# A change to a kernel

A Trainium2 kernel in raw Bass. Each change is traced through the code before it is run; then its result is given, and at the end why.

## The inputs

From the reference program:

~~~python
kernel_name = 'mk_adaln_d1_jaxref_r8_b235f4'
_drawn_inputs = setup_inputs
def setup_inputs(seed: int=0):
    np.random.seed(seed)
    _w = jnp.asarray
    def _L0_attn_setup():
        import jax, jax.numpy as jnp
        import numpy as np
        DIM = 128
        HEADS = 16
        DIM_HEAD = 64
        key = jax.random.key(seed)
        ks = jax.random.split(key, 6)
        inner = HEADS * DIM_HEAD
        s = lambda fan_in: 1.0 / np.sqrt(fan_in)
        return {'x': jax.random.normal(ks[0], (4, 512, DIM), dtype=jnp.float32), 'W_qkv': jax.random.normal(ks[1], (DIM, inner * 3), dtype=jnp.float32) * s(DIM), 'W_f': jax.random.normal(ks[2], (DIM_HEAD, DIM_HEAD), dtype=jnp.float32) * s(DIM_HEAD), 'b_f': jax.random.normal(ks[3], (DIM_HEAD,), dtype=jnp.float32) * 0.01, 'W_out': jax.random.normal(ks[4], (inner, DIM), dtype=jnp.float32) * s(inner), 'b_out': jax.random.normal(ks[5], (DIM,), dtype=jnp.float32) * 0.01}
    _L0_attn_in = _L0_attn_setup()
    def _L0_ffn_setup():
        import jax, jax.numpy as jnp
        import numpy as np
        D_MODEL = 128
        D_FFN = 256
        N_EXPERTS = 8
        TOP_K = 2
        B, S = (2, 256)
        LN_EPS = 1e-05
        key = jax.random.key(seed)
        ks = jax.random.split(key, 6)
        scale = 0.02
        x = jax.random.normal(ks[0], (B, S, D_MODEL), dtype=jnp.float32)
        w_router = jax.random.normal(ks[1], (N_EXPERTS, D_MODEL), dtype=jnp.float32) * scale
        w_gate = jax.random.normal(ks[2], (N_EXPERTS, D_FFN, D_MODEL), dtype=jnp.float32) * scale
        w_up = jax.random.normal(ks[3], (N_EXPERTS, D_FFN, D_MODEL), dtype=jnp.float32) * scale
        w_down = jax.random.normal(ks[4], (N_EXPERTS, D_MODEL, D_FFN), dtype=jnp.float32) * scale
        ln_gamma = jnp.ones((D_MODEL,), dtype=jnp.float32)
        ln_beta = jnp.zeros((D_MODEL,), dtype=jnp.float32)
        return {'x': x, 'w_router': w_router, 'w_gate': w_gate, 'w_up': w_up, 'w_down': w_down, 'ln_gamma': ln_gamma, 'ln_beta': ln_beta}
    _L0_ffn_in = _L0_ffn_setup()
    _L0_c = _w((lambda *s: np.random.randn(*s).astype(np.float32) * 0.05)(4, 128))
    _L0_wmod = _w((lambda *s: np.random.randn(*s).astype(np.float32) * 0.05)(128, 6 * 128) * 128 ** (-0.5))
    _d = {'L0_attn_x': _L0_attn_in['x'], 'L0_attn_W_qkv': _L0_attn_in['W_qkv'], 'L0_attn_W_f': _L0_attn_in['W_f'], 'L0_attn_b_f': _L0_attn_in['b_f'], 'L0_attn_W_out': _L0_attn_in['W_out'], 'L0_attn_b_out': _L0_attn_in['b_out'], 'L0_ffn_w_router': _L0_ffn_in['w_router'], 'L0_ffn_w_gate': _L0_ffn_in['w_gate'], 'L0_ffn_w_up': _L0_ffn_in['w_up'], 'L0_ffn_w_down': _L0_ffn_in['w_down'], 'L0_ffn_ln_gamma': _L0_ffn_in['ln_gamma'], 'L0_ffn_ln_beta': _L0_ffn_in['ln_beta'], 'L0_c': _L0_c, 'L0_wmod': _L0_wmod}
    _x0 = _d['L0_attn_x']
    _d['L0_attn_x'] = jax.random.normal(jax.random.fold_in(jax.random.key(seed), 1), (4, 1024, 128), dtype=_x0.dtype)
    del _x0
    return _d
def setup_inputs(seed=0):
    import zlib
    import numpy as np
    out = dict(_drawn_inputs(seed))
    spreads = {'L0_ffn_ln_gamma': (1.0, 0.2), 'L0_ffn_ln_beta': (0.0, 0.324)}
    factors = {'L0_attn_W_f': 3.586, 'L0_attn_b_f': 8.0, 'L0_attn_b_out': 4.715}
    for name, (base, spread) in spreads.items():
        noise = np.random.default_rng([zlib.crc32(name.encode()), seed]).standard_normal(out[name].shape)
        drawn = base * np.exp(spread * noise) if base else spread * noise
        out[name] = jnp.asarray(drawn.astype(out[name].dtype))
    for name, factor in factors.items():
        out[name] = (out[name] * factor).astype(out[name].dtype)
    return out
~~~

## The kernel

This version passes the check below. Parts that the changes do not touch are left out, as marked.

~~~python
from contextlib import ExitStack
import concourse.bass as bass
from concourse import mybir
ALU = mybir.AluOpType
ACT = mybir.ActivationFunctionType
F32 = mybir.dt.float32
F32R = mybir.dt.float32r
BF16 = mybir.dt.bfloat16
U32 = mybir.dt.uint32
AX_X = mybir.AxisListType.X
P = 128
def build_block(nc, x, wqkv, wf, bf, wout, bout, wrouter, wgate, wup, wdown, gamma, beta, cond, wmod, out):
    B, N, C = x.shape
    D = wf.shape[0]
    INNER = wout.shape[0]
    H = INNER // D
    E, F, _ = wgate.shape
    T = N // P
    G = T // 4
    NJ = INNER // P
    S = (2 * N + E * (P - 1)) // P
    NQ = (S + 3) // 4
    W = -(-S // 8)
    EPS = 1e-5
    BIG = 3.0e38
    assert C == P and D == 64 and H == 2 * NJ and F == 2 * P and T == 8 and E == 8 and G == 2
    ctx = ExitStack()
    with ctx:
        def sb(name, shape, dt=F32):
            return ctx.enter_context(nc.sbuf_tensor(name, shape, dt))
        def sem(name):
            return ctx.enter_context(nc.semaphore(name))
# ... lines 33 to 40 left out
        before = sb("before", [P, E, E])
        iota_s = sb("iota_s", [P, S, E])
        neg_half = sb("neg_half", [P, T])
        nothing = sb("nothing", [P, 1])
# ... lines 45 to 113 left out
        over = sb("over", [P, E, T])
        n_tiles = sb("n_tiles", [P, E])
        prior = sb("prior", [P, E, E])
# ... lines 117 to 143 left out
        bank = [ctx.enter_context(nc.psum_tensor(f"bank{i}", [P, 512], F32)) for i in range(8)]
        rows_in = nc.dram_tensor("rows_in", [S * P, P], F32, kind="Internal").ap()
        rows_out = nc.dram_tensor("rows_out", [S * P, P], F32, kind="Internal").ap()
# ... lines 147 to 163 left out
        sm = {n: sem(n) for n in names}
        hs_in = [sem(f"hs_in{q}") for q in range(NQ)]
        gathered = [sem(f"gathered{g}") for g in range(G)]
        Z = (0, 1, 4)
        MB = (6, 7, 2, 3)
        FT, HT, YB = 2, 3, 4
        SETUP_JOBS = 2 + 6 + 2 * B + 4 + 4 + E + 4
        def quad(q):
            return range(4 * q, min(4 * q + 4, S))
        block = ctx.enter_context(nc.Block())
        @block.sync
        def _(sp):
# ... lines 176 to 193 left out
            def load_x(b):
                at = bass.ds(b * (N * C), N * C)
                sp.dma_start(x_sb[:, :, :], x_flat[at].rearrange("(t p c) -> p t c", p=P, c=C)
                             ).then_inc(sm["x_in"], 16)
            def load_rows(b, dst):
                sp.wait_ge(sm["scattered"], b * (32 * T) + 32 * T)
                for q in range(NQ):
                    n = len(quad(q))
                    sp.dma_start(dst[:, 4 * q:4 * q + n, :],
                                 rows_in[4 * q * P:(4 * q + n) * P, :].rearrange("(s p) c -> p s c", p=P)
                                 ).then_inc(hs_in[q], 16)
            def store_rows(b):
                for q in range(NQ):
                    n = len(quad(q))
                    sp.wait_ge(sm["y_copied"], b * S + 4 * q + n)
                    sp.dma_start(rows_out[4 * q * P:(4 * q + n) * P, :].rearrange("(s p) c -> p s c", p=P),
                                 y_sb[:, 4 * q:4 * q + n, :]).then_inc(sm["y_stored"], 16)
            def store(b):
                at = bass.ds(b * (N * C), N * C)
                sp.wait_ge(sm["res_ready"], b + 1)
                sp.dma_start(out_flat[at].rearrange("(t p c) -> p t c", p=P, c=C), res[:, :, :]
                             ).then_inc(sm["stored"], 16)
            def load_again(b):
                sp.wait_ge(sm["x_used"], b + 2)
                load_x(b)
            def step(b, prev):
                sp.wait_ge(sm["x2_ready"], prev * G + G)
                load_x(b + 1)
                load_rows(prev, hs)
                load_again(b)
                store_rows(prev)
                store(prev)
# ... lines 226 to 242 left out
        def _(pool):
            n = [0]
            def link(ins):
                n[0] += 1
                ins.then_inc(pool_chain, 1)
                pool.wait_ge(pool_chain, n[0])
# ... lines 249 to 259 left out
            pool.memset(before[:, :, :], 1.0)
            link(pool.memset(iota_e[:, :, :], 0.0))
            def select(ap, compare, fill, base, pattern, per_row):
                link(pool.affine_select(out=ap, in_=ap, compare_op=compare, fill=fill, base=base,
                                        pattern=pattern, channel_multiplier=per_row))
            select(lower_bf[:, :], ALU.is_gt, 0.0, 0, [[1, P]], -1)
            sel_v = sel_f[:, :, :].rearrange("p j (s e) -> p j s e", s=2)
            for base in (0, -32):
                select(sel_v, ALU.not_equal, 1.0, base, [[-2, NJ], [-1, 2], [0, D]], 1)
            for s in range(2):
                select(head_mask[s * D:(s + 1) * D, :, :], ALU.not_equal, 1.0, -s, [[-2, NJ], [1, H]], 0)
            select(before[:, :, :], ALU.is_gt, 0.0, 0, [[1, E], [-1, E]], 0)
            pool.iota(iota_e[:, :, :], [[0, T], [1, E]], base=0, channel_multiplier=0,
                      allow_small_or_imprecise_dtypes=True)
            pool.iota(step128[:, :, :], [[0, E], [P, T]], base=0, channel_multiplier=0,
                      allow_small_or_imprecise_dtypes=True)
            link(pool.iota(iota_s[:, :, :], [[1, S], [0, E]], base=0, channel_multiplier=0,
                           allow_small_or_imprecise_dtypes=True))
            pool.memset(ones_col[:, :], 1.0).then_inc(const_ready, 1)
            def rsqrt(k, b):
                _, _, var_e, rstd, _ = norm_of[k]
                pool.wait_ge(sm[f"var{k}"], b + 1)
                pool.tensor_tensor(rstd[:, :], var_e[:, :], neg_half[:, :], ALU.pow).then_inc(sm[f"rstd{k}"], 1)
            def hold(name, value):
                pool.wait_ge(sm[name], value)
                pool.tensor_tensor(nothing[:, :], nothing[:, :], nothing[:, :], ALU.add).then_inc(held, 1)
            def sum_keys(b, routed=None, combined=None):
                if routed is not None:
                    rsqrt(2, routed)
                for t in range(1, T):
                    if t == 3 and combined is not None:
                        rsqrt(3, combined)
                    if t == 7 and combined is not None:
                        pool.wait_ge(sm["y_modulated"], combined + 1)
                        pool.tensor_tensor(res[:, :, :], y[:, :, :], res[:, :, :], ALU.add
                                           ).then_inc(sm["res_ready"], 1)
                    pool.wait_ge(sm["k_relu"], b * 2 * T + 2 * t + 2)
                    if t >= 2:
                        pool.wait_ge(sm["k_added"], b * (T - 1) + t - 1)
                    pool.tensor_tensor(k_sum[:, :], kf[:, 0, :] if t == 1 else k_sum[:, :], kf[:, t % 2, :],
                                       ALU.add).then_inc(sm["k_added"], 1)
            def scatter(b, end=0):
                if not (isinstance(b, int) and b == 0):
                    pool.wait_ge(held, 2 * B - 3 if end else b * 2)
                hold("route_ready", b + 1)
                for t in range(T):
                    for k in range(2):
                        at = slots_i[:, end, k * T + t:k * T + t + 1]
                        pool.indirect_dma_start(out=rows_in, out_offset=bass.IndirectOffsetOnAxis(at, 0),
                                                in_=h2[:, t, :], in_offset=None).then_inc(sm["scattered"], 16)
            def gather(b, end=0):
                pool.wait_ge(held, 2 * B - 1 if end else (2 * B - 2 if isinstance(b, int) else b * 2 + 1))
                hold("y_stored", b * (16 * NQ) + 16 * NQ)
                for t in range(T):
                    for k, y_k in enumerate((y1, y2)):
                        at = slots_i[:, end, k * T + t:k * T + t + 1]
                        pool.indirect_dma_start(out=y_k[:, t, :], out_offset=None, in_=rows_out,
                                                in_offset=bass.IndirectOffsetOnAxis(at, 0)
                                                ).then_inc(gathered[t // 4], 16)
            rsqrt(1, 0)
            pool.wait_ge(sm["stored"], 16)
            sum_keys(0)
            rsqrt(1, 1)
            sum_keys(1, 0)
            scatter(0)
            with pool.Fori(1, B - 1) as b:
                rsqrt(1, b + 1)
                gather(b - 1)
                sum_keys(b + 1, b, b - 1)
                scatter(b)
            rsqrt(2, B - 1)
            scatter(B - 1, 1)
            gather(B - 2)
            rsqrt(3, B - 2)
            pool.wait_ge(sm["y_taken"], (B - 1) * G)
            gather(B - 1, 1)
            rsqrt(3, B - 1)
        @block.scalar
        def _(act):
            act.dma_start(c_nat[:, :], cond).then_inc(in_cond, 16)
            act.dma_start(wmod_sb[:, :], wmod).then_inc(in_cond, 16)
            act.dma_start(wr_nat[:, :], wrouter).then_inc(in_cond, 16)
            act.dma_start(wg_nat, wgate.rearrange("e (k p) c -> p (e k) c", p=P)).then_inc(in_gu, 16)
            act.dma_start(wu_nat, wup.rearrange("e (k p) c -> p (e k) c", p=P)).then_inc(in_gu, 16)
            job = [0]
            def evac(dst):
                act.wait_ge(su_full, job[0] + 1)
                src = bank[job[0] % 8][:, 0:512]
                act.activation(dst, src, ACT.Copy).then_inc(su_act, 1)
                job[0] += 1
            act.wait_ge(su_full, 1)
            act.activation(wr_t[:, :], bank[0][:, 0:E], ACT.Copy)
            act.activation(c_t[:, :], bank[0][:, 16:16 + B], ACT.Silu).then_inc(su_act, 1)
            act.wait_ge(su_act, 1)
            for b in range(B):
                act.activation(c_b[:, b, :], c_t[:, b:b + 1].to_broadcast([P, P]), ACT.Copy).then_inc(c_wide, 1)
            job[0] = 1
            act.wait_ge(su_full, 2)
            act.activation(ga_col[:, :, 0], bank[1][:, 0:B], ACT.Copy).then_inc(su_act, 1)
            job[0] = 2
            for k in range(6):
                evac(wt[:, 4 * k:4 * k + 4, :])
            for k in range(2 * B):
                half = mod[:, (k // 2) * 768 + (k % 2) * 384:(k // 2) * 768 + (k % 2) * 384 + 384]
                act.wait_ge(su_full, job[0] + 1)
                act.activation(half, bank[job[0] % 8][:, 0:384], ACT.Copy).then_inc(su_act, 1)
                job[0] += 1
            for k in range(4):
                evac(wqk_hi[:, k // 2, (k % 2) * 512:(k % 2) * 512 + 512])
            for k in range(4):
                evac(vo[:, 4 * k:4 * k + 4, :])
            for e in range(E):
                evac(wgu_hi[:, e * 512:e * 512 + 512])
            for k in range(4):
                evac(wd[:, k * 512:k * 512 + 512])
            def transposed(b):
                for g in range(G):
                    act.wait_ge(sm["ht_full"], b * G + g + 1)
                    act.activation(ht_hi[:, g * 512:g * 512 + 512], bank[g][:, :], ACT.Copy).then_inc(sm["ht_act"], 1)
            def normalise(k, b, dst, src):
                _, _, _, rstd, shift_k = norm_of[k]
                act.wait_ge(sm[f"shift{k}"], b + 1)
                for t in range(T):
                    ins = act.activation(dst[:, t, :], src[:, t, :], ACT.Identity, scale=rstd[:, t:t + 1],
                                         bias=shift_k[:, t:t + 1])
                ins.then_inc(sm[f"normed{k}"], 1)
            def keys(b, routed=None, combined=None):
                for i in range(2 * T):
                    act.wait_ge(sm["k_biased"], b * 2 * T + i + 1)
                    half = kf[:, (i // 2) % 2, (i % 2) * 512:(i % 2) * 512 + 512]
                    act.activation(half, half, ACT.Relu).then_inc(sm["k_relu"], 1)
                    if routed is not None and i == 2 * 1 + 1:
                        normalise(2, routed, h2, x2)
                    if routed is not None and i == 2 * 4 + 1:
                        tokens_copied(routed)
                    if combined is not None and i == 2 * 4 + 1:
                        normalise(3, combined, y, y)
                    if routed is not None and i == 2 * 6 + 1:
                        gap_tanh(routed)
            def tokens_copied(b):
                for g in range(G):
                    act.wait_ge(sm["h2t_full"], b * G + g + 1)
                    act.activation(h2t[:, g * 512:g * 512 + 512], bank[6 + g][:, :], ACT.Copy
                                   ).then_inc(sm["h2t_copied"], 1)
            def gap_tanh(b):
                act.wait_ge(sm["gap_ready"], b + 1)
                act.activation(th[:, :], gap[:, :], ACT.Tanh, scale=0.5).then_inc(sm["tanh_done"], 1)
            def q_relu(b, g):
                for j in range(NJ):
                    i = NJ * g + j
                    act.wait_ge(sm["q_full"], b * G * NJ + i + 1)
                    act.activation(q_act[:, g, j, :], bank[Z[i % 3]][:, :], ACT.Relu, bias=bf_col[:, 0:1]
                                   ).then_inc(sm["q_ready"], 1)
            def norms(b, g):
                act.wait_ge(sm["norm_full"], b * G + g + 1)
                if g:
                    act.wait_ge(sm["normt_full"], b * G + g)
                act.activation(norm_sb[:, :], bank[5 - g][0:H, :], ACT.Copy).then_inc(sm["norm_copied"], 1)
            def recips(b, g):
                act.wait_ge(sm["rt_full"], b * G + g + 1)
                act.activation(r_parts[0:64, g, :], bank[6 + g][0:64, :], ACT.Copy).then_inc(sm["r_hi"], 1)
            def queries(b, combined=None):
                act.wait_ge(sm["g_done"], b * T + T)
                if combined is not None:
                    act.wait_ge(sm["res_ready"], combined + 1)
                for k in range(2):
                    act.activation(gt_sb[:, k * 512:k * 512 + 512], bank[2 + k][:, :], ACT.Copy
                                   ).then_inc(sm["gt_copied"], 1)
                q_relu(b, 0)
                for k in range(4):
                    act.wait_ge(sm["m_full"], b * 4 + k + 1)
                    mb = bank[MB[k]][:, :].rearrange("p (a s d) -> p a s d", a=2, s=2)
                    act.activation(m_sb[0:D, 2 * k:2 * k + 2, :], mb[0:D, :, 0, :], ACT.Copy)
                    act.activation(m_sb[D:P, 2 * k:2 * k + 2, :], mb[D:P, :, 1, :], ACT.Copy
                                   ).then_inc(sm["m_copied"], 1)
                q_relu(b, 1)
                norms(b, 0)
            def experts(b, during=None, routed=None, combined=None):
                def fhi(q):
                    w = len(quad(q)) * P
                    act.wait_ge(sm["ft_full"], b * NQ + q + 1)
                    if q >= 2:
                        act.wait_ge(sm["gu_full"], b * S + 4 * q - 4)
                    act.activation(hst_hi[:, q % 2, 0:w], bank[FT][:, 0:w], ACT.Copy).then_inc(sm["ft_hi"], 1)
                fhi(0)
                if during is not None:
                    norms(during, 1)
                    transposed(during + 1)
                for i in range(S + 1):
                    if i < S:
                        if i % 4 == 0 and i // 4 + 1 < NQ:
                            fhi(i // 4 + 1)
                        act.wait_ge(sm["gu_full"], b * S + i + 1)
                        if i >= 2:
                            act.wait_ge(sm["hid_ready"], b * S + i - 1)
                        act.activation(gate[:, i % 2, :], bank[i % 2][:, 0:F], ACT.Silu).then_inc(sm["silu_done"], 1)
                    if i >= 1:
                        act.wait_ge(sm["hidt_full"], b * S + i)
                        if i >= 3:
                            act.wait_ge(sm["y_full"], b * S + i - 2)
                        act.activation(hid_t[:, (i - 1) % 2, :], bank[HT][:, 0:F], ACT.Copy
                                       ).then_inc(sm["hidt_copied"], 1)
                    if during is not None and i in (2, 5):
                        recips(during, i // 5)
                    if routed is not None and i == 8:
                        tokens_copied(routed)
                    if routed is not None and i == 15:
                        gap_tanh(routed)
                    if combined is not None and i == 12:
                        for g in range(G):
                            weigh(combined, g)
            def weigh(b, g, end=0):
                act.wait_ge(sm["w_ready"], b + 1)
                act.wait_ge(gathered[g], b * (16 * T) + 16 * T)
                for t in range(4 * g, 4 * g + 4):
                    ins = act.activation(y[:, t, :], y1[:, t, :], ACT.Copy, scale=w1[:, end, t:t + 1])
                ins.then_inc(sm["y1_weighed"], 1)
            def attended(b, scattered=None, gathered_b=None):
                if scattered is not None:
                    act.wait_ge(sm["scattered"], scattered * (32 * T) + 32 * T)
                for g in range(G):
                    act.wait_ge(sm["out_done"], b * G * NJ + NJ * (g + 1))
                    act.activation(at_sb[:, g, :], bank[4 + g][:, :], ACT.Identity, scale=ga_now[:, 0:1],
                                   bias=ga_now[:, 1:2]).then_inc(sm["at_copied"], 1)
                    if gathered_b is not None:
                        weigh(gathered_b, g)
            transposed(0)
            keys(0)
            queries(0)
            norms(0, 1)
            recips(0, 0)
            recips(0, 1)
            transposed(1)
            attended(0)
            keys(1, 0)
            queries(1)
            with act.Fori(1, B - 1) as b:
                experts(b - 1, during=b)
                attended(b, b - 1, b - 1)
                keys(b + 1, b, b - 1)
                queries(b + 1, b - 1)
            norms(B - 1, 1)
            recips(B - 1, 0)
            recips(B - 1, 1)
            attended(B - 1, scattered=B - 2)
            experts(B - 2, routed=B - 1)
            experts(B - 1, combined=B - 2)
            act.wait_ge(sm["res_ready"], B - 1)
            for g in range(G):
                weigh(B - 1, g, 1)
        @block.vector
        def _(dve):
            n = [0]
            def link(ins):
                n[0] += 1
                ins.then_inc(dve_chain, 1)
                dve.wait_ge(dve_chain, n[0])
            def rows(ap2d, k=T):
                return ap2d.unsqueeze(1).to_broadcast([P, k, P])
            def modrow(b, k):
                return rows(mod[:, bass.ds(b * (6 * P) + k * P, P)])
            def statistics(k, src):
                stats, mv, var_e, _, _ = norm_of[k]
                for t in range(T):
                    ins = dve.bn_stats(stats[:, t, :], src[:, t, :])
                link(ins)
                for t in range(T):
                    ins = dve.bn_aggr(mv[:, t, :], stats[:, t, :])
                link(ins)
                dve.tensor_scalar(var_e[:, :], mv[:, :, 1], EPS, None, ALU.add).then_inc(sm[f"var{k}"], 1)
            def normalise(k, b, dst, src):
                _, mv, _, rstd, _ = norm_of[k]
                dve.wait_ge(sm[f"rstd{k}"], b + 1)
                for t in range(T):
                    ins = dve.tensor_scalar(dst[:, t, :], src[:, t, :], mv[:, t, 0:1], rstd[:, t:t + 1],
                                            ALU.subtract, ALU.mult)
                return ins
            dve.memset(wo_bd[:, :, :], 0.0).then_inc(wo_zeroed, 1)
            dve.memset(hs[:, :, :], 0.0).then_inc(hs_zeroed, 1)
            dve.wait_ge(const_ready, 1)
            dve.tensor_copy(sel[:, :, :], sel_f[:, :, :]).then_inc(sel_ready, 1)
            dve.wait_ge(sm["x_in"], 16)
# ... lines 542 to 546 left out
            def gate_of(v, sign):
                link(dve.tensor_scalar(sign, v, 0.0, 2.0, ALU.is_ge, ALU.mult))
                link(dve.tensor_scalar(sign, sign, -1.0, None, ALU.add))
                link(dve.tensor_tensor(v, v, sign, ALU.mult))
                link(dve.scalar_tensor_tensor(v, v, 0.25, sign, ALU.max, ALU.mult))
# ... lines 552 to 558 left out
            def rest(j, dst, hi):
                dve.wait_ge(su_act, j + 1)
                dve.tensor_tensor(dst, bank[j % 8][:, :], hi.bitcast(F32), ALU.subtract).then_inc(su_dve, 1)
# ... lines 562 to 577 left out
            def norm1(b):
                dve.wait_ge(sm["x_in"], b * 32)
                statistics(1, x_sb)
                normalise(1, b, h_sb, x_sb).then_inc(sm["x_used"], 1)
                dve.wait_ge(sm["x_used"], b + 1)
                link(dve.tensor_tensor(h_sb[:, :, :], h_sb[:, :, :], modrow(b, 1), ALU.mult))
                dve.tensor_tensor(h_sb[:, :, :], h_sb[:, :, :], modrow(b, 0), ALU.add).then_inc(sm["h_ready"], 1)
            def h_rest(b):
                for g in range(G):
                    dve.wait_ge(sm["ht_act"], b * G + g + 1)
                    o = g * 512
                    dve.tensor_tensor(ht_lo[:, o:o + 512], bank[g][:, :], ht_hi[:, o:o + 512].bitcast(F32),
                                      ALU.subtract).then_inc(sm["ht_dve"], 1)
            def wide(ap, k=E):
                return ap.unsqueeze(2).to_broadcast([P, ap.shape[1], k])
            def picks(b):
                dve.wait_ge(sm["logit_full"], b + 1)
                link(dve.tensor_copy(logit[:, :, :], bank[5][:, 0:T * E].rearrange("p (t e) -> p t e", e=E)))
                for top, pick in ((top1, pick1), (top2, pick2)):
                    link(dve.tensor_reduce(top[:, :], logit[:, :, :], AX_X, ALU.max))
                    link(dve.tensor_tensor(eq[:, :, :], logit[:, :, :], wide(top[:, :]), ALU.is_equal))
                    link(dve.scalar_tensor_tensor(code[:, :, :], eq[:, :, :], -float(E), iota_e[:, :, :],
                                                  ALU.mult, ALU.add))
                    link(dve.tensor_reduce(first[:, :], code[:, :, :], AX_X, ALU.min))
                    link(dve.tensor_tensor(pick[:, :, :], code[:, :, :], wide(first[:, :]), ALU.is_equal))
                    if top is top1:
                        link(dve.scalar_tensor_tensor(logit[:, :, :], pick[:, :, :], -BIG, logit[:, :, :],
                                                      ALU.mult, ALU.add))
                dve.tensor_tensor(picks_bf[:, T - 1:, :], pick1[:, :, :], pick2[:, :, :], ALU.add
                                  ).then_inc(sm["picks_ready"], 1)
                dve.tensor_tensor(gap[:, :], top2[:, :], top1[:, :], ALU.subtract).then_inc(sm["gap_ready"], 1)
            def route(b, end=0):
                dve.wait_ge(sm["rank_full"], b + 1)
                count = bank[6][:, 0:E].unsqueeze(2).to_broadcast([P, E, T])
                link(dve.tensor_tensor(over[:, :, :], count, step128[:, :, :], ALU.is_gt))
                link(dve.tensor_reduce(n_tiles[:, :], over[:, :, :], AX_X, ALU.add))
                link(dve.tensor_tensor(prior[:, :, :], before[:, :, :],
                                       n_tiles[:, :].unsqueeze(1).to_broadcast([P, E, E]), ALU.mult))
                link(dve.tensor_reduce(tile0[:, :], prior[:, :, :], AX_X, ALU.add))
                link(dve.scalar_tensor_tensor(slot[:, :, :], tile0[:, :].unsqueeze(1).to_broadcast([P, T, E]),
                                              float(P), bank[5][:, 64:128].rearrange("p (t e) -> p t e", e=E),
                                              ALU.mult, ALU.add))
                for k, pick in enumerate((pick1, pick2)):
                    link(dve.tensor_tensor(slot_p[:, :, :], slot[:, :, :], pick[:, :, :], ALU.mult))
                    link(dve.tensor_reduce(slots[:, k * T:(k + 1) * T], slot_p[:, :, :], AX_X, ALU.add))
                dve.tensor_copy(slots_i[:, end, :], slots[:, :]).then_inc(sm["route_ready"], 1)
                link(dve.tensor_tensor(tile1[:, :], tile0[:, :], n_tiles[:, :], ALU.add))
                link(dve.tensor_tensor(passed[:, :, :], tile1[:, :].unsqueeze(1).to_broadcast([P, S, E]),
                                       iota_s[:, :, :], ALU.is_le))
                link(dve.tensor_reduce(owner[:, 0:S], passed[:, :, :], AX_X, ALU.add))
                link(dve.scalar_tensor_tensor(coded[:, :, :], owner[:, :].rearrange("p (w k) -> p w k", k=8),
                                              float(E - 1), octal[:, :, :], ALU.min, ALU.mult))
                link(dve.tensor_reduce(owners[:, :], coded[:, :, :], AX_X, ALU.add))
                dve.tensor_copy(owners_i[:, end, :], owners[:, :]).then_inc(sm["owner_ready"], 1)
                dve.wait_ge(sm["tanh_done"], b + 1)
                dve.tensor_scalar(w2[:, end, :], th[:, :], 0.5, 0.5, ALU.mult, ALU.add)
                dve.tensor_scalar(w1[:, end, :], th[:, :], -0.5, 0.5, ALU.mult, ALU.add).then_inc(sm["w_ready"], 1)
            def shift(k, b):
                _, mv, _, rstd, shift_k = norm_of[k]
                dve.wait_ge(sm[f"rstd{k}"], b + 1)
                dve.scalar_tensor_tensor(shift_k[:, :], mv[:, :, 0], -1.0, rstd[:, :], ALU.mult, ALU.mult
                                         ).then_inc(sm[f"shift{k}"], 1)
            def norm2(b, part, src=x2):
                if part == 0:
                    dve.wait_ge(sm["x2_ready"], b * G + G)
                    statistics(2, src)
                else:
                    if part == 1:
                        link(normalise(2, b, h2, src))
                    else:
                        dve.wait_ge(sm["normed2"], b + 1)
                    link(dve.tensor_tensor(h2[:, :, :], h2[:, :, :], modrow(b, 4), ALU.mult))
                    dve.tensor_tensor(h2[:, :, :], h2[:, :, :], modrow(b, 3), ALU.add).then_inc(sm["h2_ready"], 1)
            def keys(b, routed=None, combined=None):
                bias = bf_row[:, :].unsqueeze(1).to_broadcast([P, 512 // D, D])
                for i in range(2 * T):
                    t = i // 2
                    if combined is not None and i == 1:
                        weigh(combined, halves=(1,))
                    dve.wait_ge(sm["k_full"], b * 2 * T + i + 1)
                    if i % 2 == 0 and t >= 2:
                        dve.wait_ge(sm["g_done"], b * T + t - 1)
                        dve.wait_ge(sm["k_added"], b * (T - 1) + max(1, t - 2))
                    dst = kf[:, t % 2, (i % 2) * 512:(i % 2) * 512 + 512]
                    dve.tensor_tensor(dst.rearrange("p (h d) -> p h d", d=D),
                                      bank[Z[i % 3]][:, :].rearrange("p (h d) -> p h d", d=D), bias, ALU.add
                                      ).then_inc(sm["k_biased"], 1)
                    if i % 2 and routed is not None:
                        if t == 0:
                            norm2(routed, 0)
                        elif t == 1:
                            shift(2, routed)
                        elif t == 2:
                            norm2(routed, 2)
                        elif t == 5:
                            picks(routed)
                        elif t == T - 1:
                            route(routed)
                    if i % 2 and combined is not None:
                        if t == 1:
                            statistics(3, y)
                        elif t == 3:
                            shift(3, combined)
                        elif t == 6:
                            dve.wait_ge(sm["normed3"], combined + 1)
                            dve.tensor_tensor(y[:, :, :], y[:, :, :], modrow(combined, 2), ALU.mult
                                              ).then_inc(sm["y_modulated"], 1)
            def queries(b):
                link(dve.tensor_copy(ga_now[:, :], ga_col[:, :, :].rearrange("p b k -> p (b k)")[:, bass.ds(b * 2, 2)]))
                dve.wait_ge(sm["ksum_full"], b + 1)
                dve.tensor_tensor(ks_bd[:, :, :], head_mask[:, :, :],
                                  bank[5][:, 0:NJ].unsqueeze(2).to_broadcast([P, NJ, H]), ALU.mult
                                  ).then_inc(sm["ks_ready"], 1)
            def recips(b, g):
                dve.wait_ge(sm["normt_full"], b * G + g + 1)
                link(dve.tensor_scalar(recip_in[:, :, :],
                                       bank[6 + g][:, 0:4 * H].rearrange("p (t h) -> p t h", h=H),
                                       1e-6, None, ALU.add))
                link(dve.reciprocal(recip[:, :, 0:H], recip_in[:, :, :]))
                dve.tensor_copy(recip[:, :, 32:32 + H], recip[:, :, 0:H]).then_inc(sm["r_ready"], 1)
            def recips_rest(b, g):
                dve.wait_ge(sm["r_hi"], b * G + g + 1)
                dve.tensor_tensor(r_parts[32:64, g, :], bank[6 + g][32:64, :], r_parts[32:64, g, :].bitcast(F32),
                                  ALU.subtract).then_inc(sm["r_lo"], 1)
            def experts(b, src=x2, end=0, during=None, routed=None, combined=None):
                def flo(q):
                    w = len(quad(q)) * P
                    dve.wait_ge(sm["ft_hi"], b * NQ + q + 1)
                    dve.tensor_tensor(hst_lo[:, q % 2, 0:w], bank[FT][:, 0:w],
                                      hst_hi[:, q % 2, 0:w].bitcast(F32), ALU.subtract).then_inc(sm["ft_lo"], 1)
                flo(0)
                if during is not None:
                    h_rest(during + 1)
                for i in range(S + 2):
                    if i < S:
                        if i % 4 == 0 and i // 4 + 1 < NQ:
                            flo(i // 4 + 1)
                        dve.wait_ge(sm["silu_done"], b * S + i + 1)
                        if i >= 2:
                            dve.wait_ge(sm["hidt_full"], b * S + i - 1)
                        dve.tensor_tensor(hid[:, i % 2, :], bank[i % 2][:, F:2 * F], gate[:, i % 2, :], ALU.mult
                                          ).then_inc(sm["hid_ready"], 1)
                    if i >= 2:
                        dve.wait_ge(sm["y_full"], b * S + i - 1)
                        if end and i == 2:
                            dve.wait_ge(sm["y_stored"], b * (16 * NQ))
                        dve.tensor_copy(y_sb[:, i - 2, :], bank[YB][:, 0:P]).then_inc(sm["y_copied"], 1)
                    if during is not None:
                        if i == 0:
                            recips(during, 0)
                        elif i == 2:
                            recips_rest(during, 0)
                        elif i == 3:
                            recips(during, 1)
                        elif i == 5:
                            recips_rest(during, 1)
                    if i == (20 if end else 8):
                        onto_x2(b, src)
                    if routed is not None:
                        if i == 0:
                            norm2(routed, 0, x2_end)
                        elif i == 2:
                            norm2(routed, 1, x2_end)
                        elif i == 10:
                            picks(routed)
                        elif i == 14:
                            route(routed, 1)
                    if combined is not None:
                        if i == 12:
                            weigh(combined)
                            statistics(3, y)
                        elif i == 14:
                            normalise_y(combined)
                            finish(combined)
            def onto_x2(b, src):
                dve.wait_ge(sm["stored"], b * 16 + 16)
                dve.tensor_tensor(res[:, :, :], src[:, :, :], modrow(b, 5), ALU.add)
            def weigh(b, end=0, halves=range(G)):
                dve.wait_ge(sm["w_ready"], b + 1)
                for g in halves:
                    dve.wait_ge(sm["y1_weighed"], b * G + g + 1)
                    dve.wait_ge(gathered[g], b * (16 * T) + 16 * T)
                    for t in range(4 * g, 4 * g + 4):
                        ins = dve.scalar_tensor_tensor(y[:, t, :], y2[:, t, :], w2[:, end, t:t + 1], y[:, t, :],
                                                       ALU.mult, ALU.add)
                    ins.then_inc(sm["y_taken"], 1)
                    dve.wait_ge(sm["y_taken"], b * G + g + 1)
            def normalise_y(b):
                link(normalise(3, b, y, y))
                link(dve.tensor_tensor(y[:, :, :], y[:, :, :], modrow(b, 2), ALU.mult))
            def finish(b):
                dve.tensor_tensor(res[:, :, :], y[:, :, :], res[:, :, :], ALU.add).then_inc(sm["res_ready"], 1)
            def attended(b, dst=x2, combined=None, end=False):
                for g in range(G):
                    for j in range(NJ):
                        i = NJ * g + j
                        if combined is not None and i == 13:
                            weigh(combined, halves=(0,))
                        dve.wait_ge(sm["rb_full"], b * G * NJ + i + 1)
                        if i >= 2:
                            dve.wait_ge(sm["out_done"], b * G * NJ + i - 1)
                        dve.tensor_tensor(qn[:, i % 2, :], bank[2 + i % 2][:, :], q_act[:, g, j, :], ALU.mult
                                          ).then_inc(sm["qn_ready"], 1)
                dve.wait_ge(sm["x_in"], 32 * B if end else b * 32 + 48)
                for g in range(G):
                    dve.wait_ge(sm["att_full"], b * G + g + 1)
                    dve.tensor_tensor(dst[:, 4 * g:4 * g + 4, :],
                                      bank[6 + g][:, :].rearrange("p (t c) -> p t c", c=P),
                                      x_sb[:, 4 * g:4 * g + 4, :], ALU.add).then_inc(sm["x2_ready"], 1)
            h_rest(0)
            keys(0)
            queries(0)
            norm1(1)
            recips(0, 0)
            recips_rest(0, 0)
            recips(0, 1)
            recips_rest(0, 1)
            h_rest(1)
            attended(0)
            keys(1, routed=0)
            queries(1)
            with dve.Fori(1, B - 1) as b:
                dve.sem_clear(dve_chain)
                n[0] = 0
                norm1(b + 1)
                experts(b - 1, during=b)
                attended(b, combined=b - 1)
                keys(b + 1, routed=b, combined=b - 1)
                queries(b + 1)
            dve.sem_clear(dve_chain)
            n[0] = 0
            recips(B - 1, 0)
            recips_rest(B - 1, 0)
            recips(B - 1, 1)
            recips_rest(B - 1, 1)
            attended(B - 1, dst=x2_end, end=True)
            experts(B - 2, routed=B - 1)
            experts(B - 1, src=x2_end, end=1, combined=B - 2)
            weigh(B - 1, 1)
            statistics(3, y)
            normalise_y(B - 1)
            finish(B - 1)
        @block.tensor
        def _(pe):
            job = [0]
            splits = []
            def take():
                k = job[0] - 8
                if k >= 0:
                    pe.wait_ge(su_act, k + 1)
                    if k in splits:
                        pe.wait_ge(su_dve, splits.index(k) + 1)
                job[0] += 1
                return bank[(job[0] - 1) % 8]
# ... lines 832 to 886 left out
            def product(dst, hi, lo, rhs_hi, rhs_lo):
                pe.matmul(dst, hi, rhs_hi, start=True, stop=False)
                pe.matmul(dst, hi, rhs_lo, start=False, stop=False)
                return pe.matmul(dst, lo, rhs_hi, start=False, stop=True)
            def transposes(b, ready, src, full, banks):
                pe.wait_ge(sm[ready], b + 1)
                for g in range(G):
                    for i in range(4):
                        ins = pe.transpose(bank[banks[g]][:, i * P:(i + 1) * P], src[:, 4 * g + i, :], ident[:, :])
                    ins.then_inc(sm[full], 1)
            def keys(b, routed=None):
                for t in range(T + 1):
                    if t < T:
                        for k in range(2):
# ... lines 901 to 904 left out
                            product(bank[Z[i % 3]][:, :], ht_hi[:, tok], ht_lo[:, tok], wqk_hi[:, 1, o],
                                    wqk_lo[:, 1, o]).then_inc(sm["k_full"], 1)
                    if routed is not None and t == 4:
                        transposes(routed, "h2_ready", h2, "h2t_full", (6, 7))
                    if routed is not None and t == 5:
                        logits(routed)
                    if routed is not None and t == 7:
                        ranks(routed)
                    if t >= 1:
# ... lines 914 to 917 left out
                        ins.then_inc(sm["g_done"], 1)
            def logits(b):
                pe.wait_ge(sm["h2t_copied"], b * G + G)
                for t in range(T):
                    ins = pe.matmul(bank[5][:, t * E:(t + 1) * E], h2t[:, t * P:(t + 1) * P], wr_t[:, :],
                                    start=True, stop=True)
                ins.then_inc(sm["logit_full"], 1)
            def ranks(b):
                pe.wait_ge(sm["picks_ready"], b + 1)
                rank = bank[5][:, 64:128]
                pe.matmul(rank, lower_bf[:, :], picks_bf[:, T - 1:, :], start=True, stop=False)
                for back in range(1, T):
                    pe.matmul(rank, ones_bf[:, :], picks_bf[:, T - 1 - back:2 * T - 1 - back, :], start=False,
                              stop=back == T - 1)
                for t in range(T):
                    ins = pe.matmul(bank[6][:, 0:E], ones_bf[:, :], picks_bf[:, T - 1 + t, :], start=t == 0,
                                    stop=t == T - 1)
                ins.then_inc(sm["rank_full"], 1)
            def q_features(b, g):
                for j in range(NJ):
                    i = NJ * g + j
                    if i >= 3:
                        pe.wait_ge(sm["q_ready"], b * G * NJ + i - 2)
                    f, tok = slice(j * P, (j + 1) * P), slice(g * 512, g * 512 + 512)
                    product(bank[Z[i % 3]][:, :], wqk_hi[:, 0, f], wqk_lo[:, 0, f], ht_hi[:, tok], ht_lo[:, tok]
                            ).then_inc(sm["q_full"], 1)
# ... lines 944 to 952 left out
            def norms_t(b, g):
                pe.wait_ge(sm["norm_copied"], b * G + g + 1)
                for i in range(4):
                    ins = pe.matmul(bank[6 + g][:, H * i:H * i + H], norm_sb[:, i * P:(i + 1) * P],
                                    ident[0:H, 0:H], start=True, stop=True)
                ins.then_inc(sm["normt_full"], 1)
            def recips_t(b, g):
                pe.wait_ge(sm["r_ready"], b * G + g + 1)
                pe.transpose(bank[6 + g][0:32, 0:P], recip[:, 0, 0:32], ident[:, :])
                for i in range(4):
                    ins = pe.transpose(bank[6 + g][0:64, i * P:(i + 1) * P], recip[:, i, :], ident[:, :])
                ins.then_inc(sm["rt_full"], 1)
# ... lines 965 to 995 left out
                        g, j = divmod(i - 1, NJ)
                        pe.wait_ge(sm["qn_ready"], b * G * NJ + i)
                        pe.matmul(bank[4 + g][:, :], m_sb[:, j, :], qn[:, (i - 1) % 2, :], start=j == 0,
                                  stop=j == NJ - 1).then_inc(sm["out_done"], 1)
                for g in range(G):
                    pe.wait_ge(sm["at_copied"], b * G + g + 1)
                    for i in range(4):
                        ins = pe.transpose(bank[6 + g][:, i * P:(i + 1) * P], at_sb[:, g, i * P:(i + 1) * P],
                                           ident[:, :])
                    ins.then_inc(sm["att_full"], 1)
            def next_tokens(b):
                transposes(b, "h_ready", h_sb, "ht_full", (0, 1))
            def experts(b, src=hs, end=0, during=None, routed=None):
                def experts_of(w):
                    return pe.value_load(owners_i[0:1, end, w:w + 1], min_val=0, max_val=E ** 8 - 1)
                def tokens_t(q):
                    pe.wait_ge(hs_in[q], b * 16 + 16)
                    if q >= 1:
                        pe.wait_ge(sm["ft_lo"], b * NQ + q)
                    for i, s in enumerate(quad(q)):
                        ins = pe.transpose(bank[FT][:, i * P:(i + 1) * P], src[:, s, :], ident[:, :])
                    ins.then_inc(sm["ft_full"], 1)
                pe.wait_ge(sm["owner_ready"], b + 1)
                tokens_t(0)
                word = experts_of(0)
                expert = {}
                if during is not None:
                    norms_t(during, 0)
                    next_tokens(during + 1)
                    pe.wait_ge(sm["ht_dve"], during * G + 2 * G)
                for i in range(S + 2):
                    if i < S:
                        if i % 4 == 0 and i // 4 + 1 < NQ:
                            pe.wait_ge(sm["ft_lo"], b * NQ + i // 4 + 1)
                            tokens_t(i // 4 + 1)
                        pe.wait_ge(sm["ft_lo"], b * NQ + i // 4 + 1)
                        if i >= 2:
                            pe.wait_ge(sm["hid_ready"], b * S + i - 1)
                        tok = slice((i % 4) * P, (i % 4 + 1) * P)
                        expert[i] = ((word >> (3 * (i % 8))) if i % 8 else word) & (E - 1)
                        cols = bass.ds(expert[i] * (2 * F), 2 * F)
                        product(bank[i % 2][:, :], hst_hi[:, (i // 4) % 2, tok], hst_lo[:, (i // 4) % 2, tok],
                                wgu_hi[:, cols], wgu_lo[:, cols]).then_inc(sm["gu_full"], 1)
                        if i % 8 == 7:
                            word = experts_of(i // 8 + 1)
                    if 1 <= i <= S:
                        k = i - 1
                        pe.wait_ge(sm["hid_ready"], b * S + k + 1)
                        if k >= 1:
                            pe.wait_ge(sm["hidt_copied"], b * S + k)
                        for f in range(2):
                            ins = pe.transpose(bank[HT][:, f * P:(f + 1) * P],
                                               hid[:, k % 2, f * P:(f + 1) * P], ident[:, :])
                        ins.then_inc(sm["hidt_full"], 1)
                    if i >= 2:
                        k = i - 2
                        pe.wait_ge(sm["hidt_copied"], b * S + k + 1)
                        if k >= 1:
                            pe.wait_ge(sm["y_copied"], b * S + k)
                        for f in range(2):
                            ins = pe.matmul(bank[YB][:, 0:P], hid_t[:, k % 2, f * P:(f + 1) * P],
                                            wd[:, bass.ds(expert[k] * (2 * P) + f * P, P)], start=f == 0, stop=f == 1)
                        ins.then_inc(sm["y_full"], 1)
                    if during is not None:
                        if i == 2:
                            recips_t(during, 0)
                        elif i == 3:
                            norms_t(during, 1)
                        elif i == 5:
                            recips_t(during, 1)
                    if routed is not None:
                        if i == 7:
                            transposes(routed, "h2_ready", h2, "h2t_full", (6, 7))
                        elif i == 9:
                            logits(routed)
                        elif i == 13:
                            ranks(routed)
                pe.wait_ge(sm["y_copied"], b * S + S)
            def reciprocals(b):
                norms_t(b, 0)
                recips_t(b, 0)
                norms_t(b, 1)
                recips_t(b, 1)
            next_tokens(0)
            pe.wait_ge(sm["ht_dve"], G)
            keys(0)
            queries(0)
            reciprocals(0)
            next_tokens(1)
            attend(0)
            pe.wait_ge(sm["ht_dve"], 2 * G)
            keys(1, 0)
            queries(1, 0)
            with pe.Fori(1, B - 1) as b:
                experts(b - 1, during=b)
                attend(b)
                keys(b + 1, b)
                queries(b + 1, b)
            reciprocals(B - 1)
            attend(B - 1)
            experts(B - 2, routed=B - 1)
            experts(B - 1, src=hs_end, end=1)
_INS = ['L0_attn_x', 'L0_attn_W_qkv', 'L0_attn_W_f', 'L0_attn_b_f', 'L0_attn_W_out', 'L0_attn_b_out',
        'L0_ffn_w_router', 'L0_ffn_w_gate', 'L0_ffn_w_up', 'L0_ffn_w_down', 'L0_ffn_ln_gamma', 'L0_ffn_ln_beta',
        'L0_c', 'L0_wmod']
def kernel(**inputs):
    import numpy as np
    import concourse.bacc as bacc
    from concourse import mybir as mb
    from concourse.bass_utils import run_bass_kernel_spmd
    nc = bacc.Bacc("TRN2", target_bir_lowering=False, num_devices=1)
    arrays, args = {}, []
    for name in _INS:
        a = np.ascontiguousarray(inputs[name])
        arrays[f"in_{name}"] = a
        args.append(nc.dram_tensor(f"in_{name}", a.shape, mb.dt.from_np(a.dtype), kind="ExternalInput").ap())
    shape = inputs['L0_attn_x'].shape
    args.append(nc.dram_tensor("out_x", shape, mb.dt.float32, kind="ExternalOutput").ap())
    build_block(nc, *args)
    r = run_bass_kernel_spmd(nc, [arrays], core_ids=[0])
    return r.results[0]["out_x"]
~~~

## The check

Each version is built for the chip and then run in the instruction-level simulator with its race detector on. The run must end, and the outputs must be finite and agree with the reference within bounds. A version can fail by a data race, a semaphore race, a deadlock, NaN or inf, wrong values, a read of memory that it has not written, or a refusal by the build. The simulator fills memory that was never written with NaN and refuses most reads of bytes that still belong to an earlier tile.

## Change 1, to the kernel above

~~~diff
--- before.py
+++ after.py
@@ -328,6 +328,8 @@
                 sum_keys(b + 1, b, b - 1)
                 scatter(b)
             rsqrt(2, B - 1)
+            for q in range(NQ):
+                pool.wait_ge(hs_in[q], (B - 1) * 16)
             scatter(B - 1, 1)
             gather(B - 2)
             rsqrt(3, B - 2)
@@ -461,13 +463,12 @@
                                        ).then_inc(sm["hidt_copied"], 1)
                     if during is not None and i in (2, 5):
                         recips(during, i // 5)
-                    if routed is not None and i == 8:
+                    if routed is not None and i == 5:
                         tokens_copied(routed)
-                    if routed is not None and i == 15:
+                    if routed is not None and i == 9:
                         gap_tanh(routed)
-                    if combined is not None and i == 12:
-                        for g in range(G):
-                            weigh(combined, g)
+                    if combined is not None and i in (9, 10):
+                        weigh(combined, i - 9)
             def weigh(b, g, end=0):
                 act.wait_ge(sm["w_ready"], b + 1)
                 act.wait_ge(gathered[g], b * (16 * T) + 16 * T)
@@ -736,18 +737,20 @@
                     if routed is not None:
                         if i == 0:
                             norm2(routed, 0, x2_end)
-                        elif i == 2:
+                        elif i == 1:
                             norm2(routed, 1, x2_end)
+                        elif i == 7:
+                            picks(routed)
                         elif i == 10:
-                            picks(routed)
-                        elif i == 14:
                             route(routed, 1)
                     if combined is not None:
-                        if i == 12:
-                            weigh(combined)
+                        if i in (10, 11):
+                            weigh(combined, halves=(i - 10,))
+                        elif i == 12:
                             statistics(3, y)
                         elif i == 14:
                             normalise_y(combined)
+                        elif i == 16:
                             finish(combined)
             def onto_x2(b, src):
                 dve.wait_ge(sm["stored"], b * 16 + 16)
@@ -1064,11 +1067,11 @@
                         elif i == 5:
                             recips_t(during, 1)
                     if routed is not None:
-                        if i == 7:
+                        if i == 4:
                             transposes(routed, "h2_ready", h2, "h2t_full", (6, 7))
+                        elif i == 6:
+                            logits(routed)
                         elif i == 9:
-                            logits(routed)
-                        elif i == 13:
                             ranks(routed)
                 pe.wait_ge(sm["y_copied"], b * S + S)
             def reciprocals(b):
~~~

### Trace

1. The hunks, in order.
 - Pool tail: six waits `hs_in[q] >= (B - 1) * 16` between `rsqrt(2, B - 1)` and `scatter(B - 1, 1)`.
 - ACT `experts`: `tokens_copied` moves from i 8 to 5 (banks 6, 7, `h2t`), `gap_tanh` from 15 to 9 (`gap`, `th`). The combined `weigh` moves from 12 to 9 and 10, one half each (`y`, `y1`, `w1`).
 - DVE `experts`: `norm2(routed, 1)` moves 2 to 1 (`h2`), `picks` 10 to 7 (bank 5), `route` 14 to 10 (banks 5, 6, slot 1 of `slots_i`, `owners_i`, `w1`, `w2`). `weigh` moves 12 to 10 and 11; `finish` moves 14 to 16 (`res`).
 - PE `experts`: transposes 7 to 4, logits 9 to 6, ranks 13 to 9.

2. Constants: B=4, N=1024, T=8, G=2, NJ=8, E=8. S=(2048+1016)//128=23, NQ=6. `routed` is passed only in `experts(B - 2, routed=B - 1)` and `combined` only in `experts(B - 1, combined=B - 2)`, so the loop trips (b=1, 2) emit the same expert code as before.

3. New Pool waits: 48 on each of six semaphores. `load_rows` adds 16 to each `hs_in[q]` per image, so 48 means that images 0, 1 and 2 are loaded. Can 48 be reached without the scatter being held back? `load_rows(2)` waits `scattered` for 2*256+256=768, which is `scatter(2)` in the last loop trip, before these waits on Pool. The SP tail lines are left out. PE already needs `hs_in[0]` at 48 to enter `experts(2)`, and the loads of all six quads sit in one `load_rows` call with no further wait between them. Nothing printed makes that call wait on `scatter(3)`. `rsqrt(2, 3)`, needed by DVE at i=1, is issued before the new waits. No cycle.

4. Can different loads satisfy the 48? `load_rows(3)` waits `scattered` for 1024, so it follows `scatter(3)`, which now follows the waits. `load_rows(2)` follows `scatter(2)`, which follows `route(2)` in DVE `keys(3)`, after PE had waited for all quads of image 1. The increments of neighbouring images on one semaphore therefore cannot mix. PE waits `hs_in[5] >= 48` only at i=16; Pool saw 48 before the increments to 64 could be caused, so PE's wait still means that load 2 landed.

5. `rows_in` overwrite: `scatter(3)` is now released by `route` at DVE i=10, fed by ranks at PE i=9. PE has by then waited only for quads 0 to 3 (`tokens_t(3)` at i=8). Quads 4 and 5 may still be read from `rows_in`. This suspicion is closed by the new `pool.wait_ge(hs_in[q], (B - 1) * 16)` for every q: full increments of each load mean that it has finished, as the Trainium skill says under "DMA: Bandwidth & Descriptors".

6. `h2` written at DVE i=1: could `scatter(2)` still read it? DVE `flo(0)` waits `ft_hi` 13, ACT waits `ft_full` 13, and PE waits `hs_in[0] >= 48` for it. That load waited for `scattered` 768, the completion of all 48 scatters. All readers are done before i=0.
 The statistics at i=0 raise `var2` to 4; Pool computes `rstd2`; `normalise` waits `rstd2 >= 4`. The products are linked and the last add raises `h2_ready` to 4.

7. PE i=4: `transposes` waits `h2_ready` 4, given at DVE i=1. PE i=4 already needs `hid_ready` for item 3, thus DVE i=3. Banks 6 and 7 were last read by DVE `attended(3)`, which precedes `h2_ready` on the in-order DVE.
 ACT i=5 waits `h2t_full` 7 and 8, from PE i=4. Its own `gu_full` and `hidt_full` waits concern PE i=5, where no routed work stands.
 PE i=6 logits wait `h2t_copied` 8, from the end of ACT i=5. Before them PE needs hid 5 and hidt copy 4, both available without PE i=6's logits.

8. DVE i=7: `picks` waits `logit_full` 4, from PE i=6. Before it DVE copies y 5, which needs PE i=7, later than the logits. `picks` raises `picks_ready` and `gap_ready` to 4. PE i=8 needs y copy 5, issued before `picks`.
 PE i=9 ranks wait `picks_ready` 4. They write bank 5 columns 64 to 127 and bank 6 columns 0 to 7. Bank 5's logits were read by the linked first copy in `picks`; bank 6 was read by ACT before `h2t_copied`. Neither bank is in the expert set 0, 1, 2, 3, 4. The `start=True` clearing of bank 5's bits harms nothing, as the logits are already copied out.

9. ACT i=9: `gap_tanh` waits `gap_ready` 4, from DVE i=7. ACT i=9 earlier needs y 6 and gu 9, and for silu 10 only PE i=10. DVE i=10: `route` waits `rank_full` 4 (PE i=9) and `tanh_done` 4 (end of ACT i=9). ACT i=9 waits on nothing from DVE i=10. The chain closes in increasing order 4, 5, 6, 7, 9, 10.
 `route(routed, 1)` writes column `end=1`. PE's `experts_of(2)` at i=15 reads `owners_i[0:1, 0, 2:3]`, another column. `gather(2)` reads slot 0 too.

10. `load_rows(3, hs_end)` follows the earlier `scatter(3)`. In `experts(2)` PE reads `hs`, not `hs_end`. The allocation of `hs_end` is in left-out lines; the printed expert code of image 2 uses no buffer under that name, and the attention of image 3 is over by then.

11. Combined halves in `experts(3)`. ACT i=9 runs `weigh(2, 0)`: `w_ready >= 3`, `gathered[0] >= 384`. `gather(2)` on Pool waits `y_stored` 288, all quads of image 2, whose copies end with `experts(2)`. It needs nothing of `experts(3)`. `y1_weighed` goes to 5.
 DVE i=10 waits `y1_weighed` 5 and raises `y_taken` to 5; silu 10, needed first, comes after ACT i=9. ACT i=10 treats tiles 4 to 7 while DVE may treat tiles 0 to 3: disjoint parts of `y`. DVE i=11 waits 6. Both halves precede `statistics(3, y)` at i=12 by the inner `y_taken` waits. The default `end=0` still picks image 2's weights.
 An old reader of `y`: Pool's add for image 1, closed by ACT's `res_ready >= 2` in `queries(3, 1)`.

12. i=12 raises `var3` to 3; Pool, past `gather(2)`, supplies `rstd3` 3; `normalise_y` at i=14 ends linked. `finish` at i=16 reads `y` and `res`. Does anything touch them at i=15 or 16? No: `onto_x2(3, ...)` is at i=20 and waits `stored` for 64, which needs `res_ready` 3 from i=16. ACT's final `weigh(3)` waits `res_ready >= 3`. The SP order between `store(2)` and `store_rows(3)` is left out, but 16 still lies before 20, so the printed cycle risk does not change side.
 `res` for image 2 is written at i=8 of `experts(2)`; linked operations of `route` at i=10 and of `statistics(3)` follow it before `finish`.

13. Weighing: each moved stage keeps producer before consumer, the banks stay disjoint, and slots 0 and 1 stay apart. The riskiest new access is the earlier overwrite of `rows_in` by `scatter(B - 1, 1)`, closed by the six `hs_in[q]` waits. What remains open is only the left-out SP tail and allocations. The forecast is a pass.

Verdict before the run: it passes the check (chance of passing: 90 in 100).

### Result

The version passed the check.

## Why change 1 passed

A near version failed with a data race:

~~~text
RaceCondition: Single-core race (core 0)
WRITE(rows_in) without proper synchronization with prior op READ(rows_in) that updates hs_in4 to 48, but this WRITE only waited on hs_in4 >= 32. Both are SDMA packets (numbered per (queue, engine) ring, over the whole run, in the order their producers registered them): prior is packets on HWDGE queue of SP (qSPDynamicHW) engines 0,1,2,3,4,5,6,7,8,9,10,11,12,13,14,15 (#51 on engine 0); current is packet #80 on SWDGE queue 0 (qPoolDynamic) engine 1: different DMA queues, and nothing but a waited semaphore orders packets across queues. Remedy: wait the earlier DMA's semaphore before issuing the l [cut]
[cut]
~~~

From that version to this one:

~~~diff
--- before.py
+++ after.py
@@ -329,4 +329,6 @@
                 scatter(b)
             rsqrt(2, B - 1)
+            for q in range(NQ):
+                pool.wait_ge(hs_in[q], (B - 1) * 16)
             scatter(B - 1, 1)
             gather(B - 2)
~~~

The weak place is `rows_in`. Loads of image 2 read it quad by quad, and `scatter(B - 1, 1)` overwrites it. The change moves `ranks(routed)` to PE i=9 and `route(routed, 1)` to DVE i=10. By then PE has waited only for `hs_in[0]` to `hs_in[3]`, since `tokens_t(4)` comes at i=12 and `tokens_t(5)` at i=16. `route_ready` therefore no longer carries the end of the read of quad 4.

The new loop `pool.wait_ge(hs_in[q], (B - 1) * 16)` makes Pool wait for 48 on all six semaphores before it issues the scatter. The near version differs only by these two lines. Its message names this pair: a READ that updates `hs_in4` to 48, and a WRITE that had waited only for 32.

The deciding rule stands in the message and in the Trainium skill's page "DMA: Bandwidth & Descriptors": DMAs on different queues are ordered only by a waited completion semaphore, at its full count.

In the original kernel ranks stood at PE i=13, after the `hs_in[4]` wait at i=12, which covered quads 0 to 4. No printed line there covers quad 5. Why its run passed is not shown; likely this data's scatter did not reach those rows, or a left-out line orders them. The new waits cover quad 5 too.

On a chip. No chip run of this version is shown, and a pass in the simulator leaves that open.

The trace in hindsight. The forecast was right. Step 5 decided it: it found that PE had waited only for quads 0 to 3 and closed the overwrite with the six waits. The near version's message confirms this for quad 4; for quad 5 no run shows a race. Steps 3, 10 and 12 leaned partly on left-out lines: the SP tail, the allocation of `hs_end`, and the order of `store(2)` against `store_rows(3)`. The pass settles these doubts for the simulator: no deadlock came from the new Pool waits or from `finish` at i=16, and no race was reported on `hs_end`.

To carry over. When a routing step is moved earlier and thereby releases a scatter into a DRAM buffer sooner, list which loads from that buffer the releasing chain has already waited for, semaphore by semaphore, and check that the scatter's queue waits for the rest at their full count.
